# A change to a kernel

A Trainium2 kernel in raw Bass. Each change is traced through the code before it is run; then its result is given, and at the end why.

## The inputs

From the reference program:

~~~python
kernel_name = 'mk_macaron_d1_jaxref_r8_7475c8'
~~~

The reference program's inputs, by name, type and shape:

~~~text
L0_attn_x: float32 [2, 512, 256]
L0_attn_Wq: float32 [256, 128]
L0_attn_Wk: float32 [256, 128]
L0_attn_Wkg1: float32 [256, 16]
L0_attn_Wkg2: float32 [16, 128]
L0_attn_bkg2: float32 [128]
L0_attn_Wv: float32 [256, 256]
L0_attn_Wg: float32 [256, 256]
L0_attn_bg: float32 [256]
L0_attn_Wo: float32 [256, 256]
L0_attn_ln1_w: float32 [256]
L0_attn_ln2_w: float32 [256]
L0_attn_W1: float32 [256, 704]
L0_attn_W3: float32 [256, 704]
L0_attn_W2: float32 [704, 256]
L0_ffn_weight: float32 [256, 256]
L0_ffn_bias: float32 [256]
~~~

## The kernel

This version passes the check below. Parts that the changes do not touch are left out, as marked.

~~~python
from collections import Counter
from contextlib import ExitStack
import numpy as np
import concourse.bass as bass
from concourse import mybir
F32 = mybir.dt.float32
BF16 = mybir.dt.bfloat16
F16 = mybir.dt.float16
ALU = mybir.AluOpType
ACT = mybir.ActivationFunctionType
AX = mybir.AxisListType
P = 128
B, L, D = 2, 512, 256
KC = D // P
H = 16
KD = D // 2 // H
HD = D // H
RANK = 16
HID = 704
FULL = HID // P
LAST = HID - FULL * P
OCT = P // H
QMAX = 127.0
OFFSET = 1536.0
ROUND = 12582912.0 + 0x6600
EPS = 1e-5
NORMALIZER = 16.0
KSCALE = float(D // H) ** -0.5
TABLES = {"exp": "natural_log_exp_and_others", "silu": "silu_and_others"}
TILES = B * L // P
UNITS = [(0, 0, 1), (0, 1, 1), (0, 2, 2), (1, 0, 2), (1, 2, 1), (1, 3, 1)]
NU = len(UNITS)
WIDEST = P * max(count for _, _, count in UNITS)
def whole(block):
    return block.bitcast(F16).rearrange("p (n two) -> p n two", two=2)[:, :, 0]
def batch(u):
    return UNITS[u][0]
def count(u):
    return UNITS[u][2]
def width(u):
    return P * UNITS[u][2]
def first_tile(u):
    b, first, _ = UNITS[u]
    return b * (L // P) + first
def tiles_of(u):
    return first_tile(u), first_tile(u) + count(u)
def tiles(u):
    return slice(*tiles_of(u))
def tokens(u):
    return slice(P * first_tile(u), P * first_tile(u) + width(u))
def own(u):
    _, first, _ = UNITS[u]
    return slice(P * first, P * first + width(u))
ORDER = (0, 2, 4, 6, 1, 3, 5, 7)
GROUP = 4
NG = HD // GROUP
JOINED = [(1024 if u else 512) // width(u) for u in range(NU)]
SCANS = [HD // n for n in JOINED]
CONTINUED = [u for u in range(NU) if UNITS[u][1]]
SHARED = {5: 0}
BIG = 4000.0
PAIRS = 3
def stages(text):
    return [tuple(int(w) if w.isdigit() else w for w in stage.split()) for stage in text.split(",")]
STAGES = {
    "sync": stages(
        "x 0, x 1, x 2, wload kg, x 3, wload wv, x 4, wload wkq, x 5, wload wgo, wload w13, wload w2, load 0 0, "
        "load 0 2, load 0 4, load 0 6, load 0 1, load 0 3, load 0 5, load 0 7, load 1 0, load 1 2, load 1 4, load "
        "1 6, load 1 1, load 1 3, load 1 5, load 1 7, load 2 0, load 2 2, load 2 4, load 2 6, load 2 1, load 2 3, "
        "load 2 5, load 2 7, load 3 0, load 3 2, load 3 4, load 3 6, load 3 1, load 3 3, load 3 5, load 3 7, load "
        "4 0, load 4 2, load 4 4, load 4 6, load 4 1, load 4 3, load 4 5, load 4 7, load 5 0, load 5 2, load 5 4, "
        "load 5 6, load 5 1, load 5 3, load 5 5, load 5 7, store 0, store 1, store 2, store 3, store 4, store 5"),
    "gpsimd": stages(
        "bias, xb 0, xb 1, xb 2, xb 3, xs 1 0, nbz, wvc, xs 1 1, xs 1 2, nm 0, xb 4, xs 1 3, xs 1 4, nm 1, decay "
        "0, xb 5, kv 0 0, kv 0 2, kv 0 4, kv 0 6, xs 1 5, kv 0 1, nrs 3, kv 0 3, kv 0 5, nm 2, nm 3, decay 1, kv "
        "0 7, nrs 4, kv 1 0, kv 1 2, kv 1 4, kv 1 6, kv 1 1, kv 1 3, kv 1 5, kv 1 7, nm 4, decay 2, kv 2 0, kv 2 "
        "2, kv 2 4, kv 2 6, mrs 0, nrs 5, kv 2 1, kv 2 3, nm 5, skip 0, kv 2 5, kv 2 7, kv 3 0, kv 3 2, decay 3, "
        "kv 3 4, mrs 1, kv 3 6, kv 3 1, kv 3 3, kv 3 5, kv 3 7, kv 4 0, mrs 2, kv 4 2, kv 4 4, kv 4 6, kv 4 1, kv "
        "4 3, kv 4 5, kv 4 7, decay 4, kv 5 0, kv 5 2, kv 5 4, skip 1, skip 2, kv 5 6, kv 5 1, decay 5, kv 5 3, "
        "kv 5 5, kv 5 7, x2b 0, mrs 3, mrs 4, x2b 1, x2b 2, skip 3, mrs 5, skip 4, skip 5, xs 2 0, xs 2 1, xs 2 "
        "2, x2b 3, x2b 4, xs 2 3, x2b 5, xs 2 4, xs 2 5"),
    "vector": stages(
        "consts, stats 1 0, stats 1 1, wmax, wround, wqT, amax 1 0, amax 1 1, stats 1 2, stats 1 3, vsum, ffn 1 "
        "0, stats 1 4, moments 0, amax 1 2, norm1 0, amax 1 3, ffn 1 1, stats 1 5, moments 1, ffn 1 2, amax 1 4, "
        "norm1 1, moments 2, ffn 1 3, norm1 2, amax 1 5, ffn 1 4, moments 3, scan 0 0, moments 4, scan 0 1, qs 0 "
        "0, qs 0 1, scan 0 2, scan 0 3, qs 0 2, qs 0 3, ffn 1 5, carry 1 0, og 0, scan 1 0, on 0, qs 1 0, carry 1 "
        "1, res 0, scan 1 1, qs 1 1, moments 5, carry 2 0, og 1, scan 2 0, on 1, scan 2 1, res 1, qs 2 0, qs 2 1, "
        "carry 2 1, hid 0 0, hid 0 1, scan 2 2, hid 0 2, scan 2 3, qs 2 2, qs 2 3, x2 0, scan 3 0, stats 2 0, og "
        "2, on 2, qs 3 0, hid 1 0, res 2, scan 3 1, hid 1 1, scan 3 2, qs 3 1, hid 1 2, scan 3 3, qs 3 2, qs 3 3, "
        "carry 4 0, x2 1, hid 2 0, carry 4 1, scan 4 0, og 3, hid 2 1, on 3, hid 2 2, scan 4 1, res 3, carry 5 0, "
        "carry 5 1, qs 4 0, qs 4 1, stats 2 1, scan 5 0, og 4, x2 2, amax 2 0, on 4, stats 2 2, qs 5 0, res 4, "
        "hid 3 0, scan 5 1, hid 3 1, qs 5 1, hid 3 2, amax 2 1, amax 2 2, og 5, on 5, x2 3, res 5, hid 4 0, hid 4 "
        "1, hid 4 2, stats 2 3, x2 4, hid 5 0, hid 5 1, stats 2 4, ffn 2 0, hid 5 2, amax 2 3, amax 2 4, ffn 2 1, "
        "x2 5, stats 2 5, ffn 2 2, amax 2 5, ffn 2 3, ffn 2 4, ffn 2 5"),
    "scalar": stages(
        "cen 1 0, cen 1 1, wround, wdiag, round 1 0, round 1 1, wqT, hws, xqT 1 0, xqT 1 1, cen 1 2, cen 1 3, cen "
        "1 4, gw, nrs 0, round 1 2, xnT 1 0, xqT 1 2, v 0, round 1 3, nrs 1, z 0, xqT 1 3, round 1 4, k 0, xnT 1 "
        "1, cen 1 5, xqT 1 4, nrs 2, k 1, z 1, v 1, a 0, xnT 1 2, table silu, g 0, g 1, g 2, round 1 5, xin 0, "
        "norm1 3, v 2, xqT 1 5, xnT 1 3, table exp, a 1, osq 0, z 2, xin 1, rstd 0, k 2, norm1 4, xin 2, xnT 1 4, "
        "k 3, z 3, sq 0, v 3, a 2, v 4, osq 1, k 4, norm2 0, z 4, rstd 1, table silu, g 3, norm1 5, xnT 2 0, g 4, "
        "silu 0 0, xnT 1 5, sq 1, xin 3, silu 0 1, silu 0 2, xin 4, table exp, a 3, v 5, k 5, norm2 1, z 5, osq "
        "2, xnT 2 1, rstd 2, table silu, silu 1 0, silu 1 1, sq 2, norm2 2, g 5, xnT 2 2, silu 1 2, silu 2 0, "
        "table exp, a 4, osq 3, table silu, silu 2 1, table exp, rstd 3, table silu, silu 2 2, table exp, a 5, "
        "cen 2 0, sq 3, norm2 3, osq 4, xin 5, xnT 2 3, cen 2 1, rstd 4, table silu, silu 3 0, sq 4, cen 2 2, "
        "norm2 4, silu 3 1, silu 3 2, osq 5, xnT 2 4, round 2 0, round 2 1, table exp, rstd 5, sq 5, table silu, "
        "silu 4 0, round 2 2, norm2 5, silu 4 1, silu 4 2, xnT 2 5, cen 2 3, xqT 2 0, xqT 2 1, silu 5 0, silu 5 "
        "1, silu 5 2, cen 2 4, round 2 3, xqT 2 2, round 2 4, cen 2 5, xqT 2 3, xqT 2 4, round 2 5, xqT 2 5"),
    "tensor": stages(
        "warm0 14, wquant, wscale, xqT 1 0, xqT 1 1, ffn 1 0, warm 5, gatew, warm 5, xnT 1 0, ffn 1 1, xqT 1 2, v "
        "0, ffn 1 2, kz 0, xqT 1 3, warm 8, xnT 1 1, ffn 1 3, q 0, xqT 1 4, kz 1, ffn 1 4, v 1, xnT 1 2, g 0, g "
        "1, g 2, v 2, xqT 1 5, xnT 1 3, kz 2, ffn 1 5, sum 0 0, sum 0 1, q 1, var 0, kz 3, wo 0, xnT 1 4, v 3, "
        "sum 1 0, v 4, kz 4, sum 1 1, q 2, g 3, var 1, xnT 2 0, wo 1, g 4, xnT 1 5, up 0 0, up 0 1, up 0 2, v 5, "
        "kz 5, down 0 0, down 0 1, down 0 2, sum 2 0, sum 2 1, q 3, xnT 2 1, var 2, up 1 0, wo 2, up 1 1, g 5, "
        "down 1 0, down 1 1, xnT 2 2, up 1 2, up 2 0, down 1 2, sum 3 0, sum 3 1, q 4, up 2 1, var 3, up 2 2, wo "
        "3, down 2 0, down 2 1, sum 4 0, sum 4 1, q 5, xnT 2 3, down 2 2, var 4, up 3 0, wo 4, up 3 1, up 3 2, "
        "sum 5 0, sum 5 1, xnT 2 4, down 3 0, var 5, down 3 1, down 3 2, wo 5, up 4 0, up 4 1, up 4 2, xnT 2 5, "
        "down 4 0, down 4 1, xqT 2 0, xqT 2 1, down 4 2, up 5 0, up 5 1, ffn 2 0, up 5 2, down 5 0, xqT 2 2, ffn "
        "2 1, down 5 1, down 5 2, ffn 2 2, xqT 2 3, xqT 2 4, ffn 2 3, ffn 2 4, xqT 2 5, ffn 2 5"),
}
ROTATING = (4, 5, 6, 7)
Q_BANK, O_BANK = 2, 3
PARTS = [min(NG, SCANS[u]) for u in range(NU)]
def keys_of(s):
    if s[0] in ("sum", "q", "warm", "warm0"):
        return []
    if s[0] == "wquant":
        return [("wqT", k) for k in range(KC)]
    if s[0] == "wscale":
        return [("ws",)]
    if s[0] == "up":
        return [("upa", *s[1:]), ("upb", *s[1:])]
    if s[0] == "down":
        return [("x2", s[1])]
    return [s]
def bank_plan():
    plan, fills, last, n = {}, {}, {}, 0
    used = {number: i - len(ROTATING) for i, number in enumerate(ROTATING)}
    left = Counter(key for s in STAGES["tensor"] for key in keys_of(s))
    held = set()
    for at, s in enumerate(STAGES["tensor"]):
        def idle():
            return min((number for number in ROTATING if number not in held), key=used.get)
        if s[0] == "warm":
            plan[("warm", at)] = (idle(), 0, last.get(idle()))
        for key in keys_of(s):
            n += 1
# ... lines 147 to 157 left out
PLAN = bank_plan()
def macaron_block(nc, x, w_ffn, small, gate, w_v, w_kq, w_go, w_up, w_down, out):
    ctx = ExitStack()
    with ctx:
        def sb(name, shape, dt=F32):
            return ctx.enter_context(nc.sbuf_tensor(name, shape, dt))
        def sem(name):
            return ctx.enter_context(nc.semaphore(name))
        x_in = sb("x_in", [P, TILES, D])
        x1 = sb("x1", [P, TILES, D])
        xin = sb("xin", [P, TILES, D])
        cen = sb("cen", [P, TILES, D])
        xqT = sb("xqT", [P, KC, B * L], BF16)
        xT = sb("xT", [P, KC, B * L])
        k_sb = sb("k_sb", [P, B * L])
        v_sb = sb("v_sb", [P, 2 * B * L])
        lg = sb("lg", [P, 2, WIDEST])
        rl = sb("rl", [P, 2, WIDEST])
        gs = sb("gs", [P, 2 * B * L])
        gl = sb("gl", [P, 2, WIDEST])
        gl_first = sb("gl_first", [P, 2])
        first = sb("first", [P, 2])
        kv = sb("kv", [P, sum(HD * width(u) for u in range(NU) if u not in SHARED)])
        qs = sb("qs", [P, 2, OCT * WIDEST])
        osq = sb("osq", [P, 2, 2 * WIDEST])
        og = sb("og", [P, 2, 2 * WIDEST])
        sil = sb("sil", [P, 2, 2 * WIDEST])
        hid = sb("hid", [P, 2, FULL * WIDEST])
        hid_last = sb("hid_last", [P, 2, WIDEST])
        wv = sb("wv", [P, KC, D])
        wkq = sb("wkq", [P, 2, KC, P])
        wgo = sb("wgo", [P, 4, D])
        gw = sb("gw", [P, KC, P])
        wup = sb("wup", [P, KC, 2 * HID])
        w2 = sb("w2", [P, FULL + 1, D])
# ... lines 193 to 210 left out
        stats = sb("stats", [P, TILES, 6])
        mv = sb("mv", [P, 3, TILES, 2])
        var = sb("var", [P, 2, TILES])
        amax = sb("amax", [P, 2, TILES])
        xs = sb("xs", [P, 2, TILES])
        inv = sb("inv", [P, 2, TILES])
        nvar = sb("nvar", [P, 2, TILES])
        nrs = sb("nrs", [P, 2, TILES])
        nm = sb("nm", [P, 2, TILES])
        ssum = sb("ssum", [P, TILES])
        mrs = sb("mrs", [P, TILES])
        decay = ctx.enter_context(nc.psum_tensor("bank_decay", [P, 1024], F32))
        bank = [None, None] + [ctx.enter_context(nc.psum_tensor(f"bank{i}", [P, 512], F32)) for i in range(2, 8)]
# ... lines 224 to 234 left out
        pool_step = sem("pool_step")
# ... lines 236 to 268 left out
        first_ready = sem("first_ready")
        xin_ready = sem("xin_ready")
        g_ready = sem("g_ready")
        kv_ready = sem("kv_ready")
        scanned = sem("scanned")
        carried = sem("carried")
        qs_ready = sem("qs_ready")
# ... lines 276 to 318 left out
        def to_fill(key):
            number, _, former = PLAN[key]
            if former:
                nc.tensor.wait_ge(*emptied_by(former))
                if former[0] == "kz":
                    nc.tensor.wait_ge(rl_ready, former[1] + 1)
            return bank[number], filled[number]
        def complete(eng, key):
            number, fills, _ = PLAN[key]
            eng.wait_ge(filled[number], fills)
            return bank[number]
        def rows_of(a, u):
            b, first, count = UNITS[u]
            return a[b, first * P:(first + count) * P, :].rearrange("(i p) c -> p i c", p=P)
        def all_of(a, u):
            return a[:, tiles(u), :].rearrange("p i c -> p (i c)")
        def gated(u):
            return gs[:, 2 * tokens(u).start:2 * tokens(u).stop]
        def segments(u):
            base = sum(HD * width(v) for v in range(SHARED.get(u, u)))
            return kv[:, base:base + HD * width(u)].rearrange("p (s n) -> p s n", n=width(u))
        def values(u):
            return v_sb[:, 2 * tokens(u).start:2 * tokens(u).stop]
        def nth_pair(u, c):
            return OCT * u + ORDER.index(c) + 1
        def pair(c):
            at = 2 * ORDER.index(c)
            return slice(at, at + 2)
        def quads(g):
            return slice(GROUP * g, GROUP * g + GROUP)
        def products(u, par):
            return qs[:, par, 0:OCT * width(u)].rearrange("p (s n) -> p s n", n=width(u))
        def scans_before(u):
            return sum(SCANS[:u])
        def halves_before(u):
            return 2 * sum(v < u for v in CONTINUED)
        def queries(u):
            return bank[Q_BANK][:, 0:width(u)]
        w_gate, w_out = wgo[:, 0:2, :], wgo[:, 2:4, :]
        wk, wq = wkq[:, 0, :, :], wkq[:, 1, :, :]
        w1, w3, wl = wup[:, :, 0:FULL * P], wup[:, :, FULL * P:2 * FULL * P], wup[:, :, 2 * FULL * P:2 * HID]
        bz, lnw = smalls[:, 0:1], smalls[:, 1:5].rearrange("p (i k) -> p i k", i=2)
        bgc, half_bias = smalls[:, 5:7], smalls[:, 7:7 + D]
        block = ctx.enter_context(nc.Block())
        @block.sync
        def _(sync):
            for s in STAGES["sync"]:
                if s[0] == "x":
                    u = s[1]
                    sync.dma_start(x_in[:, tiles(u), :], rows_of(x, u)).then_inc(x_loaded[u], 16)
# ... lines 369 to 382 left out
                elif s[0] == "load":
                    _, u, c = s
                    sync.wait_ge(v_ready, u + 1)
                    if u in SHARED and c == ORDER[0]:
                        former = SHARED[u]
                        sync.wait_ge(qs_ready, NG * (former + 1))
                        sync.wait_ge(carried, halves_before(former + 2))
                    if u >= 2:
                        sync.wait_ge(kv_ready, nth_pair(u - 2, c))
                    n = 2 * width(u)
                    src = values(u)[c::OCT, :]
# ... lines 394 to 401 left out
        def _(pool):
# ... lines 403 to 418 left out
            steps = 0
            def step():
                nonlocal steps
                steps += 1
                return steps
            for s in STAGES["gpsimd"]:
# ... lines 425 to 428 left out
                elif s[0] == "nbz":
                    pool.wait_ge(small_loaded, 16)
                    pool.tensor_scalar(nbz[:, :], bz[:, :], -1.0, 0.0, ALU.mult, ALU.add).then_inc(nbz_ready, 1)
                elif s[0] == "wvc":
                    pool.wait_ge(vsum_ready, 1)
# ... lines 434 to 446 left out
                elif s[0] == "xs":
                    _, st, u = s
                    pool.wait_ge(moments_ready[st], u + 1)
                    pool.tensor_scalar(var[:, st - 1, tiles(u)], mv[:, 2 * st - 2, tiles(u), 1], 1.0, EPS, ALU.mult, ALU.add
                                       ).then_inc(pool_step, 1)
                    pool.wait_ge(pool_step, step())
                    pool.tensor_tensor(var[:, st - 1, tiles(u)], var[:, st - 1, tiles(u)], half_exp[:, 0, 0:count(u)], ALU.pow
                                       ).then_inc(pool_step, 1)
                    pool.wait_ge(pool_step, step())
                    pool.wait_ge(amax_ready[st], u + 1)
                    pool.tensor_tensor(xs[:, st - 1, tiles(u)], amax[:, st - 1, tiles(u)], var[:, st - 1, tiles(u)], ALU.mult
                                       ).then_inc(pool_step, 1)
                    pool.wait_ge(pool_step, step())
                    pool.tensor_scalar(xs[:, st - 1, tiles(u)], xs[:, st - 1, tiles(u)], 1.0 / QMAX, 1e-12, ALU.mult, ALU.max
                                       ).then_inc(xs_ready[st], 1)
                elif s[0] == "nrs":
                    u = s[1]
                    pool.wait_ge(nvar_ready, u + 1)
                    pool.tensor_tensor(nrs[:, :, tiles(u)], nvar[:, :, tiles(u)], half_exp[:, :, 0:count(u)], ALU.pow
                                       ).then_inc(nrs_ready[u], 1)
                elif s[0] == "nm":
                    u = s[1]
                    pool.wait_ge(nrs_ready[u], 1)
                    for r in range(2):
                        ins = pool.tensor_tensor(nm[:, r, tiles(u)], mv[:, 1, tiles(u), 0], nrs[:, r, tiles(u)], ALU.mult)
                    ins.then_inc(pool_step, 1)
                    pool.wait_ge(pool_step, step())
                    pool.tensor_scalar(nm[:, :, tiles(u)], nm[:, :, tiles(u)], -1.0, 0.0, ALU.mult, ALU.add
                                       ).then_inc(nm_ready, 1)
                elif s[0] == "kv":
                    _, u, c = s
                    T = width(u)
                    pool.wait_ge(k_ready, u + 1)
                    pool.wait_ge(v_spread[u % 2][c], 16 * (u // 2 + 1))
                    both = segments(u)[:, pair(c), :]
                    pool.tensor_tensor(both, both, k_sb[:, tokens(u)].unsqueeze(1).broadcast_to([P, 2, T]), ALU.mult
                                       ).then_inc(kv_ready, 1)
                elif s[0] == "decay":
                    u = s[1]
                    T = width(u)
                    pool.wait_ge(rl_ready, u + 1)
                    pool.wait_ge(ln_ready, u + 1)
                    if u >= 2:
                        pool.wait_ge(a_ready, u - 1)
                    pool.tensor_tensor(gl_first[:, u % 2:u % 2 + 1], lg[:, u % 2, 0:1], rl[:, u % 2, 0:1], ALU.add)
                    pool.tensor_tensor(gl[:, u % 2, 1:T], lg[:, u % 2, 1:T], rl[:, u % 2, 1:T], ALU.add
                                       ).then_inc(gl_ready, 1)
                elif s[0] == "mrs":
                    u = s[1]
                    pool.wait_ge(ssum_ready, u + 1)
                    pool.tensor_scalar(mrs[:, tiles(u)], ssum[:, tiles(u)], 1.0 / D, EPS, ALU.mult, ALU.add
                                       ).then_inc(pool_step, 1)
                    pool.wait_ge(pool_step, step())
                    pool.tensor_tensor(mrs[:, tiles(u)], mrs[:, tiles(u)], half_exp[:, 0, 0:count(u)], ALU.pow).then_inc(mrs_ready, 1)
                elif s[0] == "skip":
                    u = s[1]
                    pool.wait_ge(res_ready, u + 1)
                    pool.tensor_tensor(x1[:, tiles(u), :], x1[:, tiles(u), :], xin[:, tiles(u), :], ALU.add
                                       ).then_inc(skip_ready, 1)
                elif s[0] == "x2b":
                    u = s[1]
                    pool.wait_ge(x2_ready, u + 1)
# ... lines 509 to 513 left out
        def _(act):
# ... lines 515 to 518 left out
            steps = 0
            def step():
                nonlocal steps
                steps += 1
                return steps
            for s in STAGES["scalar"]:
# ... lines 525 to 560 left out
                elif s[0] == "xqT":
                    _, st, u = s
                    T = width(u)
# ... lines 564 to 566 left out
                elif s[0] == "nrs":
                    u = s[1]
                    act.wait_ge(nvar_ready, u + 1)
                    act.activation(nrs[:, :, tiles(u)], nvar[:, :, tiles(u)], ACT.Ln).then_inc(scalar_step, 1)
                    act.wait_ge(scalar_step, step())
                    act.activation(nrs[:, :, tiles(u)], nrs[:, :, tiles(u)], ACT.Exp, scale=-0.5).then_inc(nrs_ready[u], 1)
                elif s[0] == "norm1":
                    u = s[1]
# ... lines 575 to 579 left out
                elif s[0] == "xnT":
                    _, st, u = s
                    T = width(u)
# ... lines 583 to 589 left out
                elif s[0] == "z":
                    u = s[1]
                    T = width(u)
# ... lines 593 to 604 left out
                elif s[0] == "a":
                    u = s[1]
                    T = width(u)
                    act.wait_ge(gl_ready, u + 1)
                    if u in CONTINUED:
                        if u - 2 in CONTINUED:
                            act.wait_ge(carried, halves_before(u - 1))
                        act.activation(first[:, u % 2:u % 2 + 1], gl_first[:, u % 2:u % 2 + 1], ACT.Exp,
                                       scale=-1.0 / NORMALIZER).then_inc(first_ready, 1)
                    if u:
                        act.wait_ge(scanned, scans_before(u))
                    decays = decay[:, 0:JOINED[u] * T].rearrange("p (s n) -> p s n", n=T)
                    act.activation(decays, gl[:, u % 2, 0:T].unsqueeze(1).broadcast_to([P, JOINED[u], T]), ACT.Exp,
                                   scale=-1.0 / NORMALIZER).then_inc(a_ready, 1)
                elif s[0] == "v":
                    u = s[1]
                    T = width(u)
                    pb = complete(act, s)
                    act.activation(values(u), pb[:, 0:2 * T], ACT.Copy).then_inc(v_ready, 1)
                elif s[0] == "k":
                    u = s[1]
                    T = width(u)
# ... lines 627 to 635 left out
                elif s[0] == "g":
                    u = s[1]
                    T = width(u)
# ... lines 639 to 643 left out
                elif s[0] == "osq":
                    u = s[1]
                    T = width(u)
                    act.wait_ge(summed, 2 * (u + 1))
                    if u >= 2:
                        complete(act, ("var", u - 2))
                    act.activation(osq[:, u % 2, 0:2 * T], bank[O_BANK][:, 0:2 * T], ACT.Square).then_inc(osq_ready, 1)
                elif s[0] == "rstd":
                    u = s[1]
                    T = width(u)
# ... lines 654 to 663 left out
                elif s[0] == "mrs":
                    u = s[1]
                    act.wait_ge(ssum_ready, u + 1)
                    act.activation(mrs[:, tiles(u)], ssum[:, tiles(u)], ACT.Ln, scale=1.0 / D, bias=epsc[:, :]
                                   ).then_inc(scalar_step, 1)
                    act.wait_ge(scalar_step, step())
                    act.activation(mrs[:, tiles(u)], mrs[:, tiles(u)], ACT.Exp, scale=-0.5).then_inc(mrs_ready, 1)
                elif s[0] == "norm2":
                    u = s[1]
# ... lines 673 to 676 left out
                elif s[0] == "silu":
                    _, u, n = s
                    T = width(u)
# ... lines 680 to 690 left out
        def _(pe):
            def project(dst, weights, u):
                for k in range(KC):
                    mm = pe.matmul(dst, weights[k], xT[:, k, tokens(u)], start=(k == 0), stop=(k == KC - 1))
                return mm
            for at, s in enumerate(STAGES["tensor"]):
# ... lines 697 to 728 left out
                elif s[0] in ("xqT", "xnT"):
                    kind, st, u = s
                    T = width(u)
# ... lines 732 to 745 left out
                elif s[0] == "ffn":
# ... lines 747 to 752 left out
                    for i in range(count(u)):
                        rows = slice(tokens(u).start + i * P, tokens(u).start + i * P + P)
                        for k in range(KC):
                            mm = pe.matmul(pb[:, i * D:i * D + D], xqT[:, k, rows], wqT[:, k, :],
                                           start=(k == 0), stop=(k == KC - 1))
                    mm.then_inc(full, 1)
                elif s[0] == "kz":
                    u = s[1]
                    T = width(u)
# ... lines 762 to 767 left out
                elif s[0] == "v":
                    u = s[1]
                    T = width(u)
                    pe.wait_ge(wv_ready, 2)
                    pe.wait_ge(xT_ready[1], u + 1)
                    pb, full = to_fill(s)
                    for t in range(2):
                        mm = project(pb[:, t * T:t * T + T], [wv[:, k, t * P:t * P + P] for k in range(KC)], u)
                    mm.then_inc(full, 1)
                elif s[0] == "q":
                    u = s[1]
                    T = width(u)
                    pe.wait_ge(xT_ready[1], u + 1)
                    pe.wait_ge(loaded["wkq"], 16)
                    if u:
                        pe.wait_ge(qs_ready, NG * u)
                    project(queries(u), [wq[:, k, :] for k in range(KC)], u).then_inc(q_ready, 1)
                elif s[0] == "g":
                    u = s[1]
                    T = width(u)
                    pe.wait_ge(loaded["wgo"], 16)
                    pe.wait_ge(xT_ready[1], u + 1)
                    pb, full = to_fill(s)
                    for t in range(2):
                        mm = project(pb[:, t * T:t * T + T], [w_gate[:, k, t * P:t * P + P] for k in range(KC)], u)
                    mm.then_inc(full, 1)
                elif s[0] == "sum":
                    _, u, par = s
                    T = width(u)
                    if u == 0 and par == 0:
                        pe.wait_ge(matrices_ready, 3)
                    if u and par == 0:
                        pe.wait_ge(og_ready, u)
                    pe.wait_ge(qs_ready, NG * u + 2 * (par + 1))
                    for i in range(GROUP):
                        mm = pe.matmul(bank[O_BANK][32 * i:32 * i + 32, 0:2 * T], pick[:, par, :],
                                       products(u, par)[:, 2 * i:2 * i + 2, :].rearrange("p t n -> p (t n)"),
                                       start=(par == 0), stop=(par == 1), tile_position=(0, 32 * i))
                    mm.then_inc(summed, 1)
                elif s[0] == "var":
                    u = s[1]
                    T = width(u)
# ... lines 810 to 815 left out
                elif s[0] == "wo":
                    u = s[1]
                    T = width(u)
# ... lines 819 to 826 left out
                elif s[0] == "up":
                    _, u, n = s
                    T = width(u)
# ... lines 830 to 840 left out
                elif s[0] == "down":
                    _, u, n = s
                    T = width(u)
# ... lines 844 to 862 left out
        def _(dve):
            steps = 0
            def step():
                nonlocal steps
                steps += 1
                return steps
            def moments(src, which, u, done):
                for i in range(*tiles_of(u)):
                    ins = dve.bn_stats(stats[:, i, :], src[:, i, :])
                ins.then_inc(vector_step, 1)
                dve.wait_ge(vector_step, step())
                for i in range(*tiles_of(u)):
                    ins = dve.bn_aggr(mv[:, which, i, :], stats[:, i, :])
                ins.then_inc(done, 1)
            for s in STAGES["vector"]:
                if s[0] == "consts":
                    dve.memset(zeros[:, :], 0.0).then_inc(zeros_ready, 1)
                    dve.wait_ge(const_step, 6)
                    dve.tensor_reduce(headmean[:, 0:H], ident[:, :].rearrange("p (m h) -> p h m", h=H), AX.X, ALU.add
                                      ).then_inc(vector_step, 1)
                    dve.wait_ge(vector_step, step())
                    dve.tensor_scalar(headmean[:, H:P].rearrange("p (m h) -> p m h", h=H),
                                      headmean[:, 0:H].unsqueeze(1).broadcast_to([P, OCT - 1, H]), 1.0 / HD, None,
                                      ALU.mult).then_inc(vector_step, 1)
                    dve.wait_ge(vector_step, step())
                    dve.tensor_copy(headmean[:, 0:H], headmean[:, H:2 * H]).then_inc(matrices_ready, 1)
                    for par in range(2):
# ... lines 890 to 892 left out
                elif s[0] == "wmax":
                    dve.wait_ge(w_loaded, 16)
                    dve.tensor_reduce(wst[:, 0:2], w_in[:, :, :], AX.X, ALU.max, apply_absolute_value=True
                                      ).then_inc(vector_step, 1)
                    dve.wait_ge(vector_step, step())
                    dve.tensor_scalar(wst[:, 2:4], wst[:, 0:2], 1e-8, 1.0 / QMAX, ALU.max, ALU.mult
                                      ).then_inc(vector_step, 1)
                    dve.wait_ge(vector_step, step())
                    dve.reciprocal(wst[:, 4:6], wst[:, 2:4]).then_inc(wscale_ready, 1)
                elif s[0] == "wround":
# ... lines 903 to 905 left out
                elif s[0] == "wqT":
                    pb = complete(dve, ("wqT", 1))
                    dve.tensor_scalar(wqT[:, 1, :], pb[:, 0:D], -OFFSET, None, ALU.add).then_inc(wqT_ready[1], 1)
                elif s[0] == "vsum":
                    dve.wait_ge(loaded["wv"], 16)
# ... lines 911 to 913 left out
                    ins.then_inc(vector_step, 1)
                    dve.wait_ge(vector_step, step())
                    dve.tensor_scalar(vsum[:, :], vsum[:, :], -1.0 / HD, None, ALU.mult).then_inc(vsum_ready, 1)
                elif s[0] == "stats":
                    _, st, u = s
# ... lines 919 to 931 left out
                elif s[0] == "xqT":
                    _, st, u = s
                    T = width(u)
                    pb = complete(dve, s)
                    dve.tensor_scalar(xqT[:, :, tokens(u)], pb[:, 0:KC * T].rearrange("p (k n) -> p k n", k=KC),
                                      -OFFSET, None, ALU.add).then_inc(xqT_ready[st], 1)
                elif s[0] == "xnT":
                    _, st, u = s
                    T = width(u)
# ... lines 941 to 947 left out
                elif s[0] == "v":
                    u = s[1]
                    T = width(u)
                    pb = complete(dve, s)
                    dve.tensor_copy(values(u), pb[:, 0:2 * T]).then_inc(v_ready, 1)
                elif s[0] == "amax":
# ... lines 954 to 957 left out
                    dve.wait_ge(amax_ready[st], u + 1)
                    dve.reciprocal(inv[:, st - 1, tiles(u)], amax[:, st - 1, tiles(u)]).then_inc(vector_step, 1)
                    dve.wait_ge(vector_step, step())
                    dve.tensor_scalar(inv[:, st - 1, tiles(u)], inv[:, st - 1, tiles(u)], -QMAX, -EPS ** -0.5 * 1e12,
                                      ALU.mult, ALU.max).then_inc(inv_ready[st], 1)
                elif s[0] == "round":
                    _, st, u = s
# ... lines 965 to 969 left out
                elif s[0] == "ffn":
# ... lines 971 to 975 left out
                    for i in range(count(u)):
                        tile = first_tile(u) + i
                        ins = dve.scalar_tensor_tensor(out=pb[:, i * D:i * D + D], in0=pb[:, i * D:i * D + D],
                                                       scalar=xs[:, st - 1, tile:tile + 1], in1=half_ws[:, :],
                                                       op0=ALU.mult, op1=ALU.mult)
                    ins.then_inc(vector_step, 1)
                    dve.wait_ge(vector_step, step())
                    if st == 1:
                        dve.wait_ge(xb_ready, u + 1)
                        base, dst = x1, x1
                    else:
                        dve.wait_ge(x2b_ready, u + 1)
                        base, dst = xin, x_in
                    dve.tensor_tensor(all_of(dst, u), all_of(base, u), pb[:, 0:count(u) * D], ALU.add
                                      ).then_inc(ffn_done[st], 1)
                elif s[0] == "moments":
                    u = s[1]
                    dve.wait_ge(ffn_done[1], u + 1)
                    moments(x1, 1, u, vector_step)
                    dve.wait_ge(vector_step, step())
                    dve.tensor_scalar(nvar[:, 0, tiles(u)], mv[:, 1, tiles(u), 1], EPS, None, ALU.add)
                    dve.tensor_scalar(nvar[:, 1, tiles(u)], mv[:, 1, tiles(u), 1], 1.0 + EPS, EPS * EPS,
                                      ALU.mult, ALU.add).then_inc(nvar_ready, 1)
                elif s[0] == "norm1":
                    u = s[1]
                    dve.wait_ge(nrs_ready[u], 1)
                    for i in range(*tiles_of(u)):
                        ins = dve.tensor_scalar(cen[:, i, :], x1[:, i, :], mv[:, 1, i, 0:1],
                                                nrs[:, 1, i:i + 1], ALU.subtract, ALU.mult)
                    ins.then_inc(xn_ready[1][u], 1)
                elif s[0] == "carry":
                    _, u, half = s
                    cols = slice(half * HD // 2, (half + 1) * HD // 2)
                    dve.wait_ge(first_ready, CONTINUED.index(u) + 1)
                    dve.wait_ge(kv_ready, OCT * u + OCT // 2 * (half + 1))
                    dve.wait_ge(scanned, scans_before(u - 1) + SCANS[u - 1] // 2 * (half + 1))
                    dve.scalar_tensor_tensor(out=segments(u)[:, cols, 0], in0=segments(u - 1)[:, cols, width(u - 1) - 1],
                                             scalar=first[:, u % 2:u % 2 + 1], in1=segments(u)[:, cols, 0],
                                             op0=ALU.mult, op1=ALU.add).then_inc(carried, 1)
                elif s[0] == "scan":
                    _, u, g = s
                    n = JOINED[u]
                    dve.wait_ge(a_ready, u + 1)
                    if u in CONTINUED:
                        dve.wait_ge(carried, halves_before(u) + 2 * g // SCANS[u] + 1)
                    else:
                        dve.wait_ge(kv_ready, OCT * u + n // 2 * (g + 1))
                    slot = segments(u)[:, n * g:n * g + n, :].rearrange("p s n -> p (s n)")
                    dve.tensor_tensor_scan(slot, decay[:, 0:n * width(u)], slot, 0.0, ALU.mult, ALU.add
                                           ).then_inc(scanned, 1)
                elif s[0] == "qs":
                    _, u, g = s
                    T = width(u)
                    columns = HD // PARTS[u]
                    par, half = divmod(columns * g, OCT)
                    dve.wait_ge(q_ready, u + 1)
                    dve.wait_ge(scanned, scans_before(u) + -(-SCANS[u] * (g + 1) // PARTS[u]))
                    if u:
                        dve.wait_ge(summed, 2 * u - 1 + par)
                    query = queries(u).unsqueeze(1).broadcast_to([P, columns, T])
                    dve.tensor_tensor(products(u, par)[:, half:half + columns, :],
                                      segments(u)[:, columns * g:columns * g + columns, :], query,
                                      ALU.mult).then_inc(qs_ready, NG // PARTS[u])
                elif s[0] == "og":
                    u = s[1]
                    T = width(u)
# ... lines 1042 to 1047 left out
                elif s[0] == "on":
                    u = s[1]
                    T = width(u)
# ... lines 1051 to 1054 left out
                    rows = og[:, u % 2, 0:2 * T].rearrange("p (t n) -> p t n", t=2)
                    dve.tensor_tensor(rows, rows, rstd, ALU.mult).then_inc(on_ready, 1)
                elif s[0] == "res":
                    u = s[1]
# ... lines 1059 to 1062 left out
                elif s[0] == "hid":
                    _, u, n = s
                    T = width(u)
# ... lines 1066 to 1070 left out
                    if n < PAIRS - 1:
                        dve.tensor_tensor(hid[:, u % 2, 2 * n * T:2 * n * T + 2 * T], sil[:, i % 2, 0:2 * T],
                                          pb[:, 0:2 * T], ALU.mult).then_inc(hid_ready, 1)
                    else:
                        pa = complete(dve, ("upa", u, n))
                        dve.tensor_tensor(hid[:, u % 2, 2 * n * T:2 * n * T + T], sil[:, i % 2, 0:T], pb[:, 0:T], ALU.mult)
                        dve.tensor_tensor(hid_last[LAST:P, u % 2, 0:T], sil[LAST:P, i % 2, T:2 * T],
                                          pa[LAST:P, T:2 * T], ALU.mult).then_inc(hid_ready, 1)
                elif s[0] == "x2":
                    u = s[1]
# ... lines 1081 to 1084 left out
def rows(w):
    return w.reshape(-1, P, w.shape[1]).transpose(1, 0, 2)
def by_column(w):
    return w.reshape(-1, H, HD).transpose(0, 2, 1).reshape(-1, D)
def by_halves(w):
    return w.reshape(-1, H, 2, OCT).transpose(0, 2, 1, 3).reshape(-1, D)
# ... lines 1091 to 1098 left out
    up = [L0_attn_W1[:, :cut], L0_attn_W3[:, :cut], L0_attn_W1[:, cut:], L0_attn_W3[:, cut:]]
    down = np.concatenate([L0_attn_W2[:cut], L0_attn_W2[cut:], L0_attn_W2[cut:]], axis=0)
# ... lines 1101 to 1112 left out
def kernel(**inputs):
    import concourse.bacc as bacc
    from concourse.bass_utils import run_bass_kernel_spmd
    nc = bacc.Bacc("TRN2", target_bir_lowering=False, num_devices=1)
    arrays = laid_out(**{name: np.asarray(a) for name, a in inputs.items()})
    args = [nc.dram_tensor(name, a.shape, mybir.dt.from_np(a.dtype), kind="ExternalInput").ap()
            for name, a in arrays.items()]
    out = nc.dram_tensor("out", (B, L, D), F32, kind="ExternalOutput").ap()
    macaron_block(nc, *args, out)
    r = run_bass_kernel_spmd(nc, [arrays], core_ids=[0])
    return r.results[0]["out"]
~~~

## The check

Each version is built for the chip and then run in the instruction-level simulator with its race detector on. The run must end, and the outputs must be finite and agree with the reference within bounds. A version can fail by a data race, a semaphore race, a deadlock, NaN or inf, wrong values, a read of memory that it has not written, or a refusal by the build. The simulator fills memory that was never written with NaN and refuses most reads of bytes that still belong to an earlier tile.

## Change 1, to the kernel above

~~~diff
--- before.py
+++ after.py
@@ -73,25 +73,25 @@
     "gpsimd": stages(
         "bias, xb 0, xb 1, xb 2, xb 3, xs 1 0, nbz, wvc, xs 1 1, xs 1 2, nm 0, xb 4, xs 1 3, xs 1 4, nm 1, decay "
         "0, xb 5, kv 0 0, kv 0 2, kv 0 4, kv 0 6, xs 1 5, kv 0 1, nrs 3, kv 0 3, kv 0 5, nm 2, nm 3, decay 1, kv "
-        "0 7, nrs 4, kv 1 0, kv 1 2, kv 1 4, kv 1 6, kv 1 1, kv 1 3, kv 1 5, kv 1 7, nm 4, decay 2, kv 2 0, kv 2 "
-        "2, kv 2 4, kv 2 6, mrs 0, nrs 5, kv 2 1, kv 2 3, nm 5, skip 0, kv 2 5, kv 2 7, kv 3 0, kv 3 2, decay 3, "
-        "kv 3 4, mrs 1, kv 3 6, kv 3 1, kv 3 3, kv 3 5, kv 3 7, kv 4 0, mrs 2, kv 4 2, kv 4 4, kv 4 6, kv 4 1, kv "
-        "4 3, kv 4 5, kv 4 7, decay 4, kv 5 0, kv 5 2, kv 5 4, skip 1, skip 2, kv 5 6, kv 5 1, decay 5, kv 5 3, "
-        "kv 5 5, kv 5 7, x2b 0, mrs 3, mrs 4, x2b 1, x2b 2, skip 3, mrs 5, skip 4, skip 5, xs 2 0, xs 2 1, xs 2 "
-        "2, x2b 3, x2b 4, xs 2 3, x2b 5, xs 2 4, xs 2 5"),
+        "0 7, nrs 4, kv 1 0, kv 1 2, kv 1 4, kv 1 6, kv 1 1, kv 1 3, kv 1 5, kv 1 7, carry 1 0, carry 1 1, nm 4, "
+        "decay 2, kv 2 0, kv 2 2, kv 2 4, kv 2 6, mrs 0, nrs 5, kv 2 1, kv 2 3, nm 5, skip 0, kv 2 5, kv 2 7, "
+        "carry 2 0, carry 2 1, kv 3 0, kv 3 2, decay 3, kv 3 4, mrs 1, kv 3 6, kv 3 1, kv 3 3, kv 3 5, kv 3 7, kv "
+        "4 0, mrs 2, kv 4 2, kv 4 4, kv 4 6, kv 4 1, kv 4 3, kv 4 5, kv 4 7, decay 4, carry 4 0, carry 4 1, kv 5 "
+        "0, kv 5 2, kv 5 4, skip 1, skip 2, kv 5 6, kv 5 1, decay 5, kv 5 3, kv 5 5, kv 5 7, carry 5 0, carry 5 "
+        "1, x2b 0, mrs 3, mrs 4, x2b 1, x2b 2, skip 3, mrs 5, skip 4, skip 5, xs 2 0, xs 2 1, xs 2 2, x2b 3, x2b "
+        "4, xs 2 3, x2b 5, xs 2 4, xs 2 5"),
     "vector": stages(
         "consts, stats 1 0, stats 1 1, wmax, wround, wqT, amax 1 0, amax 1 1, stats 1 2, stats 1 3, vsum, ffn 1 "
         "0, stats 1 4, moments 0, amax 1 2, norm1 0, amax 1 3, ffn 1 1, stats 1 5, moments 1, ffn 1 2, amax 1 4, "
         "norm1 1, moments 2, ffn 1 3, norm1 2, amax 1 5, ffn 1 4, moments 3, scan 0 0, moments 4, scan 0 1, qs 0 "
-        "0, qs 0 1, scan 0 2, scan 0 3, qs 0 2, qs 0 3, ffn 1 5, carry 1 0, og 0, scan 1 0, on 0, qs 1 0, carry 1 "
-        "1, res 0, scan 1 1, qs 1 1, moments 5, carry 2 0, og 1, scan 2 0, on 1, scan 2 1, res 1, qs 2 0, qs 2 1, "
-        "carry 2 1, hid 0 0, hid 0 1, scan 2 2, hid 0 2, scan 2 3, qs 2 2, qs 2 3, x2 0, scan 3 0, stats 2 0, og "
-        "2, on 2, qs 3 0, hid 1 0, res 2, scan 3 1, hid 1 1, scan 3 2, qs 3 1, hid 1 2, scan 3 3, qs 3 2, qs 3 3, "
-        "carry 4 0, x2 1, hid 2 0, carry 4 1, scan 4 0, og 3, hid 2 1, on 3, hid 2 2, scan 4 1, res 3, carry 5 0, "
-        "carry 5 1, qs 4 0, qs 4 1, stats 2 1, scan 5 0, og 4, x2 2, amax 2 0, on 4, stats 2 2, qs 5 0, res 4, "
-        "hid 3 0, scan 5 1, hid 3 1, qs 5 1, hid 3 2, amax 2 1, amax 2 2, og 5, on 5, x2 3, res 5, hid 4 0, hid 4 "
-        "1, hid 4 2, stats 2 3, x2 4, hid 5 0, hid 5 1, stats 2 4, ffn 2 0, hid 5 2, amax 2 3, amax 2 4, ffn 2 1, "
-        "x2 5, stats 2 5, ffn 2 2, amax 2 5, ffn 2 3, ffn 2 4, ffn 2 5"),
+        "0, qs 0 1, scan 0 2, scan 0 3, qs 0 2, qs 0 3, ffn 1 5, og 0, scan 1 0, on 0, qs 1 0, res 0, scan 1 1, "
+        "qs 1 1, moments 5, og 1, scan 2 0, on 1, scan 2 1, res 1, qs 2 0, qs 2 1, hid 0 0, hid 0 1, scan 2 2, "
+        "hid 0 2, scan 2 3, qs 2 2, qs 2 3, x2 0, scan 3 0, stats 2 0, og 2, on 2, qs 3 0, hid 1 0, res 2, scan 3 "
+        "1, hid 1 1, scan 3 2, qs 3 1, hid 1 2, scan 3 3, qs 3 2, qs 3 3, x2 1, hid 2 0, scan 4 0, og 3, hid 2 1, "
+        "on 3, hid 2 2, scan 4 1, res 3, qs 4 0, qs 4 1, stats 2 1, scan 5 0, og 4, x2 2, amax 2 0, on 4, stats 2 "
+        "2, qs 5 0, res 4, hid 3 0, scan 5 1, hid 3 1, qs 5 1, hid 3 2, amax 2 1, amax 2 2, og 5, on 5, x2 3, res "
+        "5, hid 4 0, hid 4 1, hid 4 2, stats 2 3, x2 4, hid 5 0, hid 5 1, stats 2 4, ffn 2 0, hid 5 2, amax 2 3, "
+        "amax 2 4, ffn 2 1, x2 5, stats 2 5, ffn 2 2, amax 2 5, ffn 2 3, ffn 2 4, ffn 2 5"),
     "scalar": stages(
         "cen 1 0, cen 1 1, wround, wdiag, round 1 0, round 1 1, wqT, hws, xqT 1 0, xqT 1 1, cen 1 2, cen 1 3, cen "
         "1 4, gw, nrs 0, round 1 2, xnT 1 0, xqT 1 2, v 0, round 1 3, nrs 1, z 0, xqT 1 3, round 1 4, k 0, xnT 1 "
@@ -107,18 +107,18 @@
         "1, silu 5 2, cen 2 4, round 2 3, xqT 2 2, round 2 4, cen 2 5, xqT 2 3, xqT 2 4, round 2 5, xqT 2 5"),
     "tensor": stages(
         "warm0 14, wquant, wscale, xqT 1 0, xqT 1 1, ffn 1 0, warm 5, gatew, warm 5, xnT 1 0, ffn 1 1, xqT 1 2, v "
-        "0, ffn 1 2, kz 0, xqT 1 3, warm 8, xnT 1 1, ffn 1 3, q 0, xqT 1 4, kz 1, ffn 1 4, v 1, xnT 1 2, g 0, g "
-        "1, g 2, v 2, xqT 1 5, xnT 1 3, kz 2, ffn 1 5, sum 0 0, sum 0 1, q 1, var 0, kz 3, wo 0, xnT 1 4, v 3, "
-        "sum 1 0, v 4, kz 4, sum 1 1, q 2, g 3, var 1, xnT 2 0, wo 1, g 4, xnT 1 5, up 0 0, up 0 1, up 0 2, v 5, "
-        "kz 5, down 0 0, down 0 1, down 0 2, sum 2 0, sum 2 1, q 3, xnT 2 1, var 2, up 1 0, wo 2, up 1 1, g 5, "
-        "down 1 0, down 1 1, xnT 2 2, up 1 2, up 2 0, down 1 2, sum 3 0, sum 3 1, q 4, up 2 1, var 3, up 2 2, wo "
-        "3, down 2 0, down 2 1, sum 4 0, sum 4 1, q 5, xnT 2 3, down 2 2, var 4, up 3 0, wo 4, up 3 1, up 3 2, "
-        "sum 5 0, sum 5 1, xnT 2 4, down 3 0, var 5, down 3 1, down 3 2, wo 5, up 4 0, up 4 1, up 4 2, xnT 2 5, "
-        "down 4 0, down 4 1, xqT 2 0, xqT 2 1, down 4 2, up 5 0, up 5 1, ffn 2 0, up 5 2, down 5 0, xqT 2 2, ffn "
-        "2 1, down 5 1, down 5 2, ffn 2 2, xqT 2 3, xqT 2 4, ffn 2 3, ffn 2 4, xqT 2 5, ffn 2 5"),
+        "0, ffn 1 2, kz 0, xqT 1 3, warm 8, xnT 1 1, ffn 1 3, q 0, xqT 1 4, kz 1, q 1, ffn 1 4, v 1, xnT 1 2, g "
+        "0, g 1, g 2, v 2, xqT 1 5, xnT 1 3, kz 2, ffn 1 5, sum 0 0, sum 0 1, q 2, var 0, kz 3, wo 0, xnT 1 4, v "
+        "3, sum 1 0, v 4, kz 4, sum 1 1, g 3, var 1, q 3, xnT 2 0, wo 1, g 4, xnT 1 5, up 0 0, up 0 1, up 0 2, v "
+        "5, kz 5, down 0 0, down 0 1, down 0 2, sum 2 0, sum 2 1, q 4, xnT 2 1, var 2, up 1 0, wo 2, up 1 1, g 5, "
+        "down 1 0, down 1 1, xnT 2 2, up 1 2, up 2 0, down 1 2, sum 3 0, sum 3 1, up 2 1, var 3, up 2 2, wo 3, q "
+        "5, down 2 0, down 2 1, sum 4 0, sum 4 1, xnT 2 3, down 2 2, var 4, up 3 0, wo 4, up 3 1, up 3 2, sum 5 "
+        "0, sum 5 1, xnT 2 4, down 3 0, var 5, down 3 1, down 3 2, wo 5, up 4 0, up 4 1, up 4 2, xnT 2 5, down 4 "
+        "0, down 4 1, xqT 2 0, xqT 2 1, down 4 2, up 5 0, up 5 1, ffn 2 0, up 5 2, down 5 0, xqT 2 2, ffn 2 1, "
+        "down 5 1, down 5 2, ffn 2 2, xqT 2 3, xqT 2 4, ffn 2 3, ffn 2 4, xqT 2 5, ffn 2 5"),
 }
-ROTATING = (4, 5, 6, 7)
-Q_BANK, O_BANK = 2, 3
+ROTATING = (5, 6, 7)
+Q_BANKS, O_BANK = (2, 4), 3
 PARTS = [min(NG, SCANS[u]) for u in range(NU)]
 def keys_of(s):
     if s[0] in ("sum", "q", "warm", "warm0"):
@@ -177,6 +177,7 @@
         gl = sb("gl", [P, 2, WIDEST])
         gl_first = sb("gl_first", [P, 2])
         first = sb("first", [P, 2])
+        brought = sb("brought", [P, 2, HD])
         kv = sb("kv", [P, sum(HD * width(u) for u in range(NU) if u not in SHARED)])
         qs = sb("qs", [P, 2, OCT * WIDEST])
         osq = sb("osq", [P, 2, 2 * WIDEST])
@@ -353,7 +354,7 @@
         def halves_before(u):
             return 2 * sum(v < u for v in CONTINUED)
         def queries(u):
-            return bank[Q_BANK][:, 0:width(u)]
+            return bank[Q_BANKS[u % 2]][:, 0:width(u)]
         w_gate, w_out = wgo[:, 0:2, :], wgo[:, 2:4, :]
         wk, wq = wkq[:, 0, :, :], wkq[:, 1, :, :]
         w1, w3, wl = wup[:, :, 0:FULL * P], wup[:, :, FULL * P:2 * FULL * P], wup[:, :, 2 * FULL * P:2 * HID]
@@ -481,6 +482,17 @@
                     both = segments(u)[:, pair(c), :]
                     pool.tensor_tensor(both, both, k_sb[:, tokens(u)].unsqueeze(1).broadcast_to([P, 2, T]), ALU.mult
                                        ).then_inc(kv_ready, 1)
+                elif s[0] == "carry":
+                    _, u, half = s
+                    cols = slice(half * HD // 2, (half + 1) * HD // 2)
+                    pool.wait_ge(first_ready, CONTINUED.index(u) + 1)
+                    pool.wait_ge(kv_ready, OCT * u + OCT // 2 * (half + 1))
+                    pool.wait_ge(scanned, scans_before(u - 1) + SCANS[u - 1] // 2 * (half + 1))
+                    pool.tensor_scalar(brought[:, u % 2, cols], segments(u - 1)[:, cols, width(u - 1) - 1],
+                                       first[:, u % 2:u % 2 + 1], 0.0, ALU.mult, ALU.add).then_inc(pool_step, 1)
+                    pool.wait_ge(pool_step, step())
+                    pool.tensor_tensor(segments(u)[:, cols, 0], segments(u)[:, cols, 0], brought[:, u % 2, cols], ALU.add
+                                       ).then_inc(carried, 1)
                 elif s[0] == "decay":
                     u = s[1]
                     T = width(u)
@@ -779,8 +791,8 @@
                     T = width(u)
                     pe.wait_ge(xT_ready[1], u + 1)
                     pe.wait_ge(loaded["wkq"], 16)
-                    if u:
-                        pe.wait_ge(qs_ready, NG * u)
+                    if u >= 2:
+                        pe.wait_ge(qs_ready, NG * (u - 1))
                     project(queries(u), [wq[:, k, :] for k in range(KC)], u).then_inc(q_ready, 1)
                 elif s[0] == "g":
                     u = s[1]
@@ -1003,15 +1015,6 @@
                         ins = dve.tensor_scalar(cen[:, i, :], x1[:, i, :], mv[:, 1, i, 0:1],
                                                 nrs[:, 1, i:i + 1], ALU.subtract, ALU.mult)
                     ins.then_inc(xn_ready[1][u], 1)
-                elif s[0] == "carry":
-                    _, u, half = s
-                    cols = slice(half * HD // 2, (half + 1) * HD // 2)
-                    dve.wait_ge(first_ready, CONTINUED.index(u) + 1)
-                    dve.wait_ge(kv_ready, OCT * u + OCT // 2 * (half + 1))
-                    dve.wait_ge(scanned, scans_before(u - 1) + SCANS[u - 1] // 2 * (half + 1))
-                    dve.scalar_tensor_tensor(out=segments(u)[:, cols, 0], in0=segments(u - 1)[:, cols, width(u - 1) - 1],
-                                             scalar=first[:, u % 2:u % 2 + 1], in1=segments(u)[:, cols, 0],
-                                             op0=ALU.mult, op1=ALU.add).then_inc(carried, 1)
                 elif s[0] == "scan":
                     _, u, g = s
                     n = JOINED[u]
~~~

### Trace

1. Hunks in order.
 - `STAGES["gpsimd"]`: `carry u 0, carry u 1` added after `kv 1 7`, `kv 2 7`, `decay 4` and `kv 5 7`.
 - `STAGES["vector"]`: the eight carries leave; the rest keeps its order.
 - `STAGES["tensor"]`: `q 1` to `q 5` move earlier or near their old place.
 - `ROTATING` loses bank 4; `Q_BANKS` is `(2, 4)`.
 - New SBUF `brought` [128, 2, 16].
 - `queries(u)` picks bank 2 or 4 by parity.
 - New Pool `carry`: `first`, `kv`, `brought`, `pool_step`, `carried`.
 - The `q` wait becomes `NG * (u - 1)` for `u >= 2`.
 - The DVE `carry` handler goes.

2. Constants. Widths are 128, 128, 256, 256, 128, 128. `HD` = 16, `JOINED` = 4, 8, 4, 4, 8, 8, `SCANS` = 4, 2, 4, 4, 2, 2, and `scans_before` for 0 to 5 is 0, 4, 6, 10, 14, 16. `CONTINUED` = 1, 2, 4, 5, so `halves_before` for 1 to 6 is 0, 2, 4, 4, 6, 8. `brought` costs 128 bytes per partition, which is small growth.

3. Is the arithmetic of the new carry the same? The old form was `in0 * first + in1`. The new one writes `brought = segments(u-1)[..., last] * first + 0.0`, waits `pool_step`, then adds `segments(u)[:, cols, 0]`. Both operands are [128, 8], all SBUF fp32. The scalar is one pointer plus an immediate. GpSimd touches no PSUM here, which matches the PSUM page of the Trainium skill. Values agree.

4. Who orders the reads of the carry? For u = 1: `first_ready` 1 (from `a 1`), `kv_ready` 12 then 16, `scanned` 0+2 then 0+4. Scans of unit 0 take four segments each, so two cover columns 0 to 7. For u = 2: `first_ready` 2, `kv_ready` 20 and 24, `scanned` 5 and 6. For u = 5: `first_ready` 4, `scanned` 15 and 16. Every byte read has been awaited. Closed by the three `pool.wait_ge` lines.

5. Is `brought` safe on reuse? Slot 1 serves units 1 and 5, slot 0 units 2 and 4, halves on disjoint columns. The write is followed by `pool.wait_ge(pool_step, step())` before its read; each carry has one increment and one `step()`, so the counter stays matched with `xs`, `nm` and `mrs`. Carry 4 waits `scanned` 12, past all scans of unit 2, and those waited `carried` 4; the old reads are complete.

6. Does the scan see the full column 0? `scan 1 0` waits `carried` 0+0+1 = 1, `scan 1 1` waits 2. `scan 2 0` and `2 1` wait 3, `2 2` and `2 3` wait 4. `scan 4 0`/`4 1` wait 5/6, `scan 5 0`/`5 1` wait 7/8. `carried` rises on the last instruction of each carry, in Pool order, and the carry itself waited `kv_ready`. The removed DVE block thus leaves no missing wait.

7. Is `first` overwritten under a Pool read? `a 4` waits `carried` 4 (carry 2 finished), since 2 is in `CONTINUED`. `a 5` has no such wait because 3 is absent, but `a 4`, earlier on ACT, waited `carried` 4, which covers carry 1 too. Shared storage: `load 5` waits `carried` `halves_before(2)` = 2 and `qs_ready` 4, so carry 1 has finished reading unit 0's bytes.

8. Query banks. q 0 and q 1 write banks 2 and 4 with no wait: first use of each. q 2 waits `qs_ready` 4, all of unit 0's reads (increments 1 each); q 3 waits 8 (unit 1 increments by 2, twice); q 4 waits 12, q 5 waits 16. `qs u` waits `q_ready` u+1, and reads finish before the same bank is rewritten. Two engines now meet on different banks, 2 against 4. The `xT_ready[1]` counts 2 to 6 are met by `xnT 1 1` to `xnT 1 5`, each earlier on the queue.

9. Can Pool block in a circle at a carry? Carry 1 needs `a 1` and `scan 0 3`. `a 1` needs `decay 1`, and `norm1 3` before it on ACT can use `nm 3`; both precede on Pool. `scan 0 3` follows `moments 4` and `qs 0 1`, whose producers are earlier. `nm 4`, after the carry, serves `norm1 4`, which follows `a 1`. Carry 2 needs `a 2`, gated by `decay 2`, and `scan 1 1`, gated by carry 1. `nrs 5` before it needs `moments 5`, reached after `qs 1 1`; no need of carry 2. Open so far: units 4 and 5.

10. Carry 4 needs `a 4`, which needs `decay 4` (just before) and `scanned` 14, `scan 3 3`. Carry 5 needs `a 5`: `decay 5` is earlier, and `scanned` 16 needs `scan 4 1`, after carry 4. `mrs 3`, behind carry 5, is awaited by `norm2 3`, which follows `a 5` and `sq 3`. No circle.

11. Do three rotating banks hold? `bank_plan` and `emptied_by` are partly left out, so the walk assumes the printed `min(..., key=used.get)` choice. Is there always a free bank? Only `x2` spans several stages; it holds one, leaving two for `upa` and `upb`. `up 1 2` under x2 1 fits.

12. Circles through reuse. Start: wqT 0, wqT 1, ws take three banks, and `xqT 1 0` reuses the first after ACT `wqT`. Middle: `var 1` follows `v 4`, behind `a 2`, which needs `scan 1 1`; that needs carry 1 only. `up 0 0` follows `wo 1`, emptied by `res 1`, behind `scan 2 1`, which needs carry 2; that needs nothing from `up 0 0`.
 `up 2 0` waits `hid 1 2`, behind `qs 3 1`, which needs q 3 and `summed` 5: both earlier on PE. `up 2 1` may wait `x2 1`, behind `qs 3 3`, satisfied by sum 2 1. `up 2 2` waits `hid 2 1`, behind `scan 4 0` and `og 3`; carry 4 and sum 3 precede.

13. End: `up 3 2` may wait `res 4` or `hid 3 1`; `wo 4` and carry 5 come first. `up 5 2` may wait `hid 5 1`, whose `up 5 1` came first. `down 5 0` may wait DVE `ffn 2 0`, issued before `hid 5 2`, with PE `ffn 2 0` already done. `xqT 2 2` waits `hid 5 2`; its `up 5 2` is earlier. No circle appears.

14. Forecast. The riskiest new access is Pool's write to `segments(u)[:, cols, 0]` between kv and scan. It is closed by `pool.wait_ge(kv_ready, ...)` before it and `dve.wait_ge(carried, ...)` after it. The remaining doubt is the tighter three-bank plan, whose deciding lines are partly left out. No fault follows from the printed lines; a pass is expected.

Verdict before the run: it passes the check (chance of passing: 86 in 100).

### Result

The version passed the check.

## Why change 1 passed

A near version deadlocked:

~~~text
DeadlockException: Deadlock detected!
simulate(): machine quiescent with 38 timeline(s) still parked — deadlock:
  Core 0: PL waits for ACT, ACT waits for PL.
  Core 0: PL is stuck at I-522 (EventSemaphore, just before kernel.py:491): first_ready (Sem199) is 2 and must be >= 3. ACT I-953 (Activation, kernel.py:624) would add 1, but comes 1 instruction after I-952, where ACT is stuck; 1 more instruction would add to it.
  Core 0: A
~~~

From that version to this one:

~~~diff
--- before.py
+++ after.py
@@ -77,5 +77,5 @@
         "decay 2, kv 2 0, kv 2 2, kv 2 4, kv 2 6, mrs 0, nrs 5, kv 2 1, kv 2 3, nm 5, skip 0, kv 2 5, kv 2 7, "
         "carry 2 0, carry 2 1, kv 3 0, kv 3 2, decay 3, kv 3 4, mrs 1, kv 3 6, kv 3 1, kv 3 3, kv 3 5, kv 3 7, kv "
-        "4 0, mrs 2, kv 4 2, kv 4 4, kv 4 6, kv 4 1, kv 4 3, kv 4 5, kv 4 7, carry 4 0, carry 4 1, decay 4, kv 5 "
+        "4 0, mrs 2, kv 4 2, kv 4 4, kv 4 6, kv 4 1, kv 4 3, kv 4 5, kv 4 7, decay 4, carry 4 0, carry 4 1, kv 5 "
         "0, kv 5 2, kv 5 4, skip 1, skip 2, kv 5 6, kv 5 1, decay 5, kv 5 3, kv 5 5, kv 5 7, carry 5 0, carry 5 "
         "1, x2b 0, mrs 3, mrs 4, x2b 1, x2b 2, skip 3, mrs 5, skip 4, skip 5, xs 2 0, xs 2 1, xs 2 2, x2b 3, x2b "
~~~

The carries move to the Pool queue, where `decay` already runs, so a carry can now block the instruction that its own wait depends on. By its code, `carry 4` waits `pool.wait_ge(first_ready, CONTINUED.index(u) + 1)`, which is 3. That third increment comes from ACT's `a 4`, which first waits `act.wait_ge(gl_ready, u + 1)`, that is 5. Only Pool's `decay 4` raises `gl_ready` to 5.

This version lists `decay 4, carry 4 0, carry 4 1`, so the producer is issued first. `decay 1`, `decay 2` and `decay 5` also precede their carries.

The near version lists `carry 4 0, carry 4 1, decay 4`. Its message fits exactly: Pool is stuck with `first_ready` 2 where 3 is needed, and the increment is ACT I-953, one instruction behind I-952 where ACT is stuck. The message as printed does not name I-952's semaphore. Before that increment `a 4` waits only `gl_ready` 5 and `carried` 4, and carries 1 and 2, earlier on Pool, have met the second, so the unmet wait is `gl_ready`. Pool waits for ACT and ACT for Pool.

The deciding rule comes from the code: on an in-order queue, a wait must not stand ahead of the same queue's instruction that its increment depends on. The carry's data order is held by `first_ready`, `kv_ready`, `scanned`, `pool_step` and `carried`, and the query banks by `q_ready` and `qs_ready`.

On a chip. No chip run of this version is shown, and a pass in the simulator leaves that open.

The trace in hindsight. Step 10 decided it: "`a 4`, which needs `decay 4` (just before)" names the exact order that the near version breaks.

Step 8 is false in "with no wait": q 0 and q 1 each wait `xT_ready[1]` (1 and 2) and `loaded["wkq"]` at 16; what they lack is a `qs_ready` wait.

Step 12 is false in "needs carry 1 only": besides `carried` 2, which is carry 1, `scan 1 1` waits `a_ready` 2.

Steps 11 to 13 rested on `bank_plan`, partly left out, and on `emptied_by`, whose definition is not printed at all (step 11 calls it partly left out), so their bank reuses are guesses. Step 9 leaned on ACT's `norm1` handler, whose body is not printed. The pass settles that three rotating banks do not deadlock in the simulator.

To carry over. When a stage moves to another engine's in-order queue, follow each of its waits back through the other engines, and check that any instruction of the new queue on that path is issued before the moved stage.
